# Token mixing, state-space convolution and a mixture-of-experts layer in one kernel

A Trainium2 kernel in raw Bass, and a series of changes to it. Each change is traced through the code, then its result is given.

The kernel runs in phases: token mixing, a state-space convolution, a router, experts and a combining step, with DRAM scratch tensors between them. In `phase_tokens` the tensor engine multiplies 64 pairs of batches, four pairs to a turn over 16 turns, into `ps_s` and then `ps_h`. The scalar engine copies each `ps_h[k]` into slot `k` of the four-slot buffer `h1`, the sync engine stores that slot to `h1_dram`, and the vector engine takes its statistics. One turn later the scalar engine normalises the slot from `h1` into `xn`, which the next phase reads. Counting semaphores such as `h1_ready`, `h1_stored[k]`, `norm_ready` and `norm_done` order the engines and the reuse of each slot.

## The inputs

The reference program's inputs, by name, type and shape:

~~~text
x: float32 [128, 125, 256]
L0_tok_Wv: float32 [256, 256]
L0_tok_bv: float32 [256]
L0_tok_Wo: float32 [256, 256]
L0_tok_bo: float32 [256]
L0_tok_decay_w: float32 [32]
L0_attn_log_dt: float32 [256]
L0_attn_log_A_real: float32 [256, 32]
L0_attn_A_imag: float32 [256, 32]
L0_attn_C: float32 [256, 32, 2]
L0_attn_D: float32 [256]
L0_ffn_rW1: float32 [256, 1024]
L0_ffn_rb1: float32 [1024]
L0_ffn_rW2: float32 [1024, 1024]
L0_ffn_rb2: float32 [1024]
L0_ffn_rW3: float32 [1024, 8]
L0_ffn_rb3: float32 [8]
L0_ffn_eW1: float32 [8, 256, 1024]
L0_ffn_eb1: float32 [8, 1024]
L0_ffn_eW2: float32 [8, 1024, 256]
L0_ffn_eb2: float32 [8, 256]
~~~

## The kernel

This version passes the check below. Parts that the changes do not touch are left out, as marked.

~~~python
from contextlib import ExitStack
import concourse.bass as bass
from concourse import mybir
F32 = mybir.dt.float32
F32R = mybir.dt.float32r
BF16 = mybir.dt.bfloat16
I32 = mybir.dt.int32
ALU = mybir.AluOpType
ACT = mybir.ActivationFunctionType
AX = mybir.AxisListType.X
P = 128
B, TIN, C = 128, 125, 256
T = TIN + 1
TAPS = 32
NM = 32
CC = C // P
HID = 1024
HC = HID // P
E = 8
CAP = int(T / E * 1.25)
SL = E * CAP
HSL = SL // 2
EPS = 1e-5
GB = 4
NG = B // GB
GT = GB * T
PAIRS = B // 2
STEP = 4
TURNS = PAIRS // STEP
LPAD = 256
HANKEL = 32
HANKEL_SLOTS = 4
# ... lines 33 to 35 left out
ROUND = 12582912.0
TWO_PI = 6.283185307179586
# ... lines 38 to 40 left out
PI_BELOW = 3.1415925
def wait(eng, sem, value):
    if isinstance(value, int) and value <= 0:
        return
    eng.wait_ge(sem, value)
def wait_apart(eng, sem, value, passed):
    wait(eng, sem, value)
    if not isinstance(value, int):
        eng.sem_inc(passed, 1)
class Chain:
    def __init__(self, eng, sem, base=0):
        self.eng, self.sem, self.base, self.n = eng, sem, base, 0
# ... lines 53 to 81 left out
RSTD_STEPS = 2 + 3 * 3
def load_hankel(eng, scratch, hankel, i, s):
    n = HANKEL // HANKEL_SLOTS
    rows = bass.AP(scratch["kern"].tensor, (i * HANKEL + s * n) * LPAD, [[1, T], [LPAD, n], [1, P]])
    eng.dma_start(hankel["rows"][:, s * n:(s + 1) * n, :], rows).then_inc(hankel["loaded"][s], 16)
def phase_tokens(nc, A, scratch, xn, hankel):
    h1_dram, kern_dram, taps_dram = scratch["h1"], scratch["kern"], scratch["taps"]
    with ExitStack() as ctx:
        def sb(name, shape, dt=F32):
            return ctx.enter_context(nc.sbuf_tensor(name, shape, dt))
        def sem(name):
            return ctx.enter_context(nc.semaphore(name))
        ident = sb("a_ident", [P, P])
        ones = sb("a_ones", [P, P])
        tap_row = sb("tap_row", [1, LPAD])
        tap_all = sb("tap_all", [P, TAPS])
        tap_sum = sb("tap_sum", [P, 1])
        conv_rev = sb("conv_rev", [TIN, T])
        conv = sb("conv", [TIN, T])
        wv = sb("wv", [P, CC, C])
        wo = sb("wo", [P, CC, C])
        woT = sb("woT", [P, CC, C])
        bv = sb("bv", [P, CC])
        bv_sum = sb("bv_sum", [P, CC])
        bv_rows = sb("bv_rows", [P, CC, T])
        bo_row = sb("bo_row", [1, C])
        PART = 32
        sel_f32 = sb("sel_f32", [2 * PART, T])
        sel = sb("sel", [2 * PART, T], F32R)
        bias = sb("bias", [2 * PART, 2, C], F32R)
        w_hi = sb("w_hi", [P, CC, C], F32R)
        w_lo = sb("w_lo", [P, CC, C], F32R)
        x_in = sb("x_in", [TIN, STEP, 2, C])
        s_hi = sb("s_hi", [P, STEP, 2 * CC * T], F32R)
        s_lo = sb("s_lo", [P, STEP, 2 * CC * T], F32R)
        h1 = sb("h1", [T, STEP, 2, C])
        stats = sb("stats", [T, 2 * STEP, 6])
        mv = sb("mv", [T, 2 * STEP, 2])
        var = sb("var", [T, 2 * STEP])
        rstd = sb("rstd", [T, 2 * STEP])
        newton = sb("newton", [T, 2 * STEP])
        shift = sb("shift", [T, 2 * STEP])
        far_space = ExitStack()
        def far(name, shape, dt=F32):
            return far_space.enter_context(nc.sbuf_tensor(name, shape, dt, side="right"))
        logs = far("logs", [P, 2 + CC * NM])
        exps = far("exps", [P, 2 + CC * NM])
        a_im = far("a_im", [P, CC, NM])
        c_in = far("c_in", [P, CC, NM, 2])
        d_skip = far("d_skip", [P, CC])
        s0 = far("s0", [P, 2 + CC * NM])
        s1 = far("s1", [P, 2 + CC * NM])
        s2 = far("s2", [P, 2 + CC * NM])
        s3 = far("s3", [P, 2 + CC * NM], I32)
        g = {n: far("g_" + n, [P, CC, NM]) for n in
             ("are", "xr", "yi", "mag", "sin", "cos", "zr", "zi", "den", "ir", "ii", "cr", "ci", "t", "u")}
        NA, NB = 8, 16
# ... lines 139 to 145 left out
        AH = NA // 4
# ... lines 147 to 150 left out
        hankel["rows"] = hankel["space"].enter_context(nc.sbuf_tensor("rows_in", [T, HANKEL, P], F32, side="right"))
        ps_s = [ctx.enter_context(nc.psum_tensor(f"ps_s{n}", [P, 512], F32)) for n in range(STEP)]
        ps_h = [ctx.enter_context(nc.psum_tensor(f"ps_h{n}", [P, 512], F32)) for n in range(STEP)]
        ps_w, ps_b = ps_h[0:CC], ps_h[CC]
        consts_made = sem("consts_made")
        taps_in = sem("taps_in")
# ... lines 157 to 171 left out
        x_loaded = [sem(f"x_loaded{k}") for k in range(STEP)]
        h1_stored = [sem(f"h1_stored{k}") for k in range(STEP)]
        conv_done = sem("conv_done")
        s_hi_ready = sem("s_hi_ready")
        s_lo_ready = sem("s_lo_ready")
        proj_done = sem("proj_done")
        h1_ready = sem("h1_ready")
        stats_done = sem("stats_done")
        aggr_done = sem("aggr_done")
        rstd_chain = sem("rstd_chain")
        norm_ready = sem("norm_ready")
        norm_done = sem("norm_done")
        sel_made = sem("sel_made")
        passed_act = sem("a_passed_act")
        passed_dve = sem("a_passed_dve")
        def load_x(sp, u, k):
            for t in (slice(0, 112), slice(112, TIN)):
                sp.dma_start(x_in[t, k], A["x"][bass.ds(2 * u, 2), t].rearrange("b t c -> t b c"))\
                  .then_inc(x_loaded[k], 16)
        block = ctx.enter_context(nc.Block())
        @block.sync
        def _(sp):
            sp.dma_start(wo[:], A["L0_tok_Wo"].rearrange("(k p) n -> p k n", p=P)).then_inc(weights_in, 16)
            sp.dma_start(wv[:], A["L0_tok_Wv"].rearrange("(k p) n -> p k n", p=P)).then_inc(weights_in, 16)
            sp.dma_start(bo_row[:], A["L0_tok_bo"].rearrange("(a n) -> a n", a=1)).then_inc(weights_in, 16)
            sp.dma_start(tap_all[:], bass.AP(A["L0_tok_decay_w"].tensor, 0, [[0, P], [1, TAPS]]))\
              .then_inc(weights_in, 16)
            for k in range(STEP):
                load_x(sp, k, k)
            def turn(i, load=True, store=True):
                if load:
                    for k in range(STEP):
                        wait(sp, conv_done, i * STEP + k + 1)
                        load_x(sp, (i + 1) * STEP + k, k)
                if store:
                    for k in range(STEP):
                        v = (i - 1) * STEP + k
                        wait(sp, h1_ready, v + 1)
                        sp.dma_start(h1_dram[:, bass.ds(2 * v, 2), :], h1[:, k]).then_inc(h1_stored[k], 16)
            turn(0, store=False)
            with sp.Fori(1, TURNS - 1) as i:
                turn(i)
            sp.wait_ge(kern_out, 16)
            for s in range(HANKEL_SLOTS):
                load_hankel(sp, scratch, hankel, 0, s)
            turn(TURNS - 1, load=False)
            turn(TURNS, load=False)
            for k in range(STEP):
                sp.wait_ge(h1_stored[k], 16 * TURNS)
        @block.gpsimd
        def _(pool):
            pool.memset(tap_row[:], 0.0).then_inc(consts_made, 1)
            pool.memset(ident[:], 0.0).then_inc(setup_pool, 1)
            pool.memset(ones[:], 1.0).then_inc(consts_made, 1)
            pool.memset(sel_f32[:], 0.0).then_inc(sel_made, 1)
            pool.wait_ge(setup_pool, 1)
            pool.affine_select(out=ident[:], in_=ident[:], compare_op=ALU.not_equal, fill=1.0, base=0,
                               pattern=[[-1, P]], channel_multiplier=1).then_inc(consts_made, 1)
            pool.wait_ge(consts_made, 3)
            for n in range(2):
# ... lines 232 to 246 left out
            def wide(x, m):
                return x[:].rearrange("p g (o n) -> p g o n", o=1).to_broadcast((P, CC, m, NM))
# ... lines 249 to 278 left out
                    def v_of(x):
                        return x[:, c, :, :].rearrange("p (o b) n -> p o b n", o=1).to_broadcast((P, AH, NB, NM))
# ... lines 281 to 297 left out
        def _(act):
            act.dma_start(bv[:], A["L0_tok_bv"].rearrange("(c p) -> p c", p=P),
                          allow_slow_non_contiguous=True).then_inc(weights_in, 16)
            act.wait_ge(consts_made, 1)
            act.dma_start(tap_row[0:1, TIN - TAPS:TIN], A["L0_tok_decay_w"].rearrange("(a n) -> a n", a=1))\
               .then_inc(taps_in, 16)
            act.wait_ge(taps_in, 16)
            act.dma_start(taps_dram, tap_row[:]).then_inc(taps_out, 16)
            act.wait_ge(taps_out, 16)
            act.dma_start(conv_rev[:], bass.AP(taps_dram.tensor, 0, [[1, TIN], [1, T]])).then_inc(conv_in, 16)
            act.dma_start(logs[:, 0:2], A["L0_attn_log_dt"].rearrange("(c p) -> p c", p=P),
                          allow_slow_non_contiguous=True).then_inc(modes_in, 16)
            act.dma_start(logs[:, 2:2 + CC * NM].rearrange("p (c n) -> p c n", c=CC),
                          A["L0_attn_log_A_real"].rearrange("(c p) n -> p c n", p=P)).then_inc(modes_in, 16)
            act.dma_start(a_im[:], A["L0_attn_A_imag"].rearrange("(c p) n -> p c n", p=P)).then_inc(modes_in, 16)
            act.dma_start(c_in[:], A["L0_attn_C"].rearrange("(c p) n r -> p c n r", p=P)).then_inc(modes_in, 16)
            act.dma_start(d_skip[:], A["L0_attn_D"].rearrange("(c p) -> p c", p=P),
                          allow_slow_non_contiguous=True).then_inc(modes_in, 16)
            def normalise(i, k):
                if k == 0:
                    wait_apart(act, norm_ready, i + 1, passed_act)
                for j in range(2):
                    n = 2 * k + j
                    act.activation(xn[:, bass.ds(2 * (i * STEP + k) + j, 1), :].rearrange("p o c -> p (o c)"),
                                   h1[:, k, j], ACT.Identity, bias=shift[:, n:n + 1], scale=rstd[:, n:n + 1])\
                       .then_inc(norm_done, 1)
            def turn(i, conv=True, proj=True, norm=True):
                if conv:
                    for k in range(STEP):
                        u = i * STEP + k
                        act.wait_ge(conv_done, u + 1)
                        wait(act, proj_done, u - STEP + 1)
                        act.activation(s_hi[:, k], ps_s[k][:, 0:2 * CC * T], ACT.Copy).then_inc(s_hi_ready, 1)
                if norm:
                    normalise(i - 2, 0)
                for k in range(STEP):
                    if norm and k + 1 < STEP:
                        normalise(i - 2, k + 1)
                    if proj:
                        v = (i - 1) * STEP + k
                        act.wait_ge(proj_done, v + 1)
                        wait(act, norm_done, 2 * (v - STEP + 1))
                        wait(act, h1_stored[k], 16 * (i - 1))
                        act.copy(h1[:, k], ps_h[k][0:T, :].rearrange("p (b c) -> p b c", b=2)).then_inc(h1_ready, 1)
            turn(0, proj=False, norm=False)
            act.wait_ge(angles_ready, 1)
            act.activation(g["sin"][:], g["yi"][:], ACT.Sin).then_inc(sines_ready, 1)
            act.activation(g["cos"][:], g["t"][:], ACT.Sin).then_inc(sines_ready, 1)
            turn(1, norm=False)
            with act.Fori(2, TURNS) as i:
                turn(i)
            turn(TURNS, conv=False)
            turn(TURNS + 1, conv=False, proj=False)
        @block.vector
        def _(dve):
            ch = Chain(dve, setup)
            dve.wait_ge(weights_in, 80)
            ch.step(dve.reduce_sum(tap_sum[:], tap_all[:], AX))
            ch.step(dve.tensor_scalar(bv_sum[:], bv[:], tap_sum[:, 0:1], None, ALU.mult))
            dve.wait_ge(consts_made, 3)
            for c in range(CC):
                ch.step(dve.tensor_scalar(bv_rows[:, c, :], ones[:, 0:T], bv_sum[:, c:c + 1], None, ALU.mult))
            dve.wait_ge(woT_done, 1)
            for c in range(CC):
                dve.tensor_copy(woT[:, c, :], ps_w[c][:, 0:C]).then_inc(woT_copied, 1)
# ... lines 363 to 369 left out
            for j in range(2):
                ch.step(dve.tensor_copy(bias[:, j], ps_b[0:2 * PART, 0:C]))
            for j in range(2):
                low = slice(PART, 2 * PART)
                ins = dve.tensor_tensor(bias[low, j], ps_b[low, 0:C], bias[low, j].bitcast(F32), ALU.subtract)
            ins.then_inc(weights_ready, 1)
            m = {n: x[:].rearrange("p c n -> p (c n)") for n, x in g.items()}
# ... lines 377 to 413 left out
                ch.step(dve.tensor_tensor(m["u"], m["u"], m["t"], ALU.add))
                c_re = c_in[:].rearrange("p c n r -> p (c n) r")[:, :, 0]
                c_im = c_in[:].rearrange("p c n r -> p (c n) r")[:, :, 1]
                ch.step(dve.tensor_tensor(m["cr"], m["den"], c_re, ALU.mult))
                ch.step(dve.tensor_tensor(m["t"], m["u"], c_im, ALU.mult))
                ch.step(dve.tensor_tensor(m["cr"], m["cr"], m["t"], ALU.subtract))
                ch.step(dve.tensor_scalar(m["cr"], m["cr"], 2.0, None, ALU.mult))
                ch.step(dve.tensor_tensor(m["ci"], m["den"], c_im, ALU.mult))
                ch.step(dve.tensor_tensor(m["t"], m["u"], c_re, ALU.mult))
                ch.step(dve.tensor_tensor(m["ci"], m["ci"], m["t"], ALU.add))
                dve.tensor_scalar(m["ci"], m["ci"], 2.0, None, ALU.mult).then_inc(modes_ready, 1)
            def turn(i, conv=True, proj=True):
                if conv:
                    for k in range(STEP):
                        u = i * STEP + k
                        dve.wait_ge(s_hi_ready, u + 1)
                        dve.tensor_tensor(s_lo[:, k], ps_s[k][:, 0:2 * CC * T], s_hi[:, k].bitcast(F32),
                                          ALU.subtract).then_inc(s_lo_ready, 1)
                if proj:
                    for k in range(STEP):
                        v = (i - 1) * STEP + k
                        dve.wait_ge(h1_ready, v + 1)
                        for j in range(2):
                            dve.bn_stats(stats[:, 2 * k + j, :], h1[:, k, j]).then_inc(stats_done, 1)
                    v = (i - 1) * STEP
                    wait_apart(dve, stats_done, 2 * (v + STEP), passed_dve)
                    for n in range(2 * STEP):
                        dve.bn_aggr(mv[:, n, :], stats[:, n, :]).then_inc(aggr_done, 1)
                    dve.wait_ge(aggr_done, 2 * (v + STEP))
                    wait(dve, norm_done, 2 * v)
                    ch = Chain(dve, rstd_chain, (i - 1) * RSTD_STEPS)
                    rstd_steps(ch, dve, mv[:, :, 1], var[:], rstd[:], newton[:])
                    dve.scalar_tensor_tensor(shift[:], mv[:, :, 0], -1.0, rstd[:], ALU.mult, ALU.mult)\
                       .then_inc(norm_ready, 1)
            turn(0, proj=False)
            angles()
            turn(1)
            modes()
            with dve.Fori(2, TURNS) as i:
                turn(i)
            turn(TURNS, conv=False)
        @block.tensor
        def _(pe):
            pe.wait_ge(consts_made, 3)
            pe.wait_ge(weights_in, 80)
# ... lines 459 to 471 left out
            pe.wait_ge(weights_ready, 2)
            def turn(i, conv_=True, proj=True):
                if conv_:
                    for k in range(STEP):
                        u = i * STEP + k
                        pe.wait_ge(x_loaded[k], 32 * (i + 1))
                        wait(pe, s_lo_ready, u - STEP + 1)
                        for j in range(2):
                            for c in range(CC):
                                n = (j * CC + c) * T
                                last = pe.matmul(ps_s[k][:, n:n + T], x_in[:, k, j, c * P:(c + 1) * P], conv[:],
                                                 start=True, stop=True)
                        last.then_inc(conv_done, 1)
                if proj:
                    for k in range(STEP):
                        v = (i - 1) * STEP + k
                        wait(pe, s_lo_ready, v + 1)
                        wait(pe, h1_ready, v - STEP + 1)
                        pe.matmul(ps_h[k][0:T, :], sel[:], bias[:].rearrange("p b c -> p (b c)"), start=True, stop=False)
                        for j in range(2):
                            for c in range(CC):
                                n = (j * CC + c) * T
                                last = matmul3(pe, ps_h[k][0:T, j * C:(j + 1) * C], s_hi[:, k, n:n + T],
                                               s_lo[:, k, n:n + T], w_hi[:, c, :], w_lo[:, c, :], False,
                                               j == 1 and c == CC - 1)
                        last.then_inc(proj_done, 1)
            turn(0, proj=False)
            turn(1)
            with pe.Fori(2, TURNS) as i:
                turn(i)
            turn(TURNS, conv_=False)
def phase_states(nc, A, scratch, xn, hankel, raw1):
    CH = 4
    UNITS = 8
    TURNS_B = C // (CH * UNITS)
    LD = 2
    SLOTS = UNITS // LD
    assert UNITS * CH == HANKEL and SLOTS == HANKEL_SLOTS
    y_dram, rows_in, toep_loaded = scratch["y"], hankel["rows"], hankel["loaded"]
    with ExitStack() as ctx:
        toep = ctx.enter_context(nc.sbuf_tensor("toep", [T, UNITS * CH, T], F32))
        ps = [ctx.enter_context(nc.psum_tensor(f"ps_y{n}", [P, CH, P], F32)) for n in range(UNITS)]
        toep_ready = ctx.enter_context(nc.semaphore("toep_ready"))
        y_done = ctx.enter_context(nc.semaphore("y_done"))
        y_ready = ctx.enter_context(nc.semaphore("y_ready"))
        y_stored = ctx.enter_context(nc.semaphore("y_stored"))
        raw_in = ctx.enter_context(nc.semaphore("raw_in"))
        passed_dve = ctx.enter_context(nc.semaphore("b_passed_dve"))
        block = ctx.enter_context(nc.Block())
        def store_y(eng, half):
            c = slice(half * P, (half + 1) * P)
            for n in range(4):
                b = slice(n * B // 4, (n + 1) * B // 4)
                eng.dma_start(y_dram[:, b, c], xn[:, b, c]).then_inc(y_stored, 16)
        @block.sync
        def _(sp):
            def turn(i):
                for s in range(SLOTS):
                    wait(sp, toep_ready, (i - 1) * SLOTS + s + 1)
                    load_hankel(sp, scratch, hankel, i, s)
# ... lines 532 to 539 left out
        def _(dve):
            def turn(i):
                for s in range(SLOTS):
                    dve.wait_ge(toep_loaded[s], 16 * (i + 1))
                    wait_apart(dve, y_done, (i - 1) * UNITS + (s + 1) * LD, passed_dve)
                    h = slice(s * LD * CH, (s + 1) * LD * CH)
                    dve.tensor_copy(toep[:, h, :], rows_in[:, h, T - 1::-1]).then_inc(toep_ready, 1)
# ... lines 547 to 550 left out
        def _(pe):
            def turn(i):
                for n in range(UNITS):
                    if n % LD == 0:
                        pe.wait_ge(toep_ready, i * SLOTS + n // LD + 1)
                    wait(pe, y_ready, (i - 1) * UNITS + n + 1)
                    for c in range(CH):
                        h = (i * UNITS + n) * CH + c
                        last = pe.matmul(ps[n][0:T, c, :], toep[:, n * CH + c, :], xn[:, :, bass.ds(h, 1)].rearrange("p b o -> p (b o)"),
                                         start=True, stop=True)
                    last.then_inc(y_done, 1)
# ... lines 562 to 565 left out
        def _(act):
            def turn(i):
                for n in range(UNITS):
                    h = (i * UNITS + n) * CH
                    act.wait_ge(y_done, i * UNITS + n + 1)
                    act.copy(xn[:, :, bass.ds(h, CH)], ps[n][0:T].rearrange("p h b -> p b h")).then_inc(y_ready, 1)
            turn(0)
            with act.Fori(1, TURNS_B // 2) as i:
# ... lines 574 to 578 left out
def phase_router(nc, A, scratch, w, raw, place, gate):
    h1_dram, y_dram, h2_dram, rows_dram = scratch["h1"], scratch["y"], scratch["h2"], scratch["rows"]
    NT = HC
    RELU = 4
    MM = 4
    with ExitStack() as ctx:
        def sb(name, shape, dt=F32, side="left"):
            return ctx.enter_context(nc.sbuf_tensor(name, shape, dt, side=side))
        def sem(name):
            return ctx.enter_context(nc.semaphore(name))
        h1 = sb("c_h1", [T, GB, C])
        y = sb("c_y", [T, GB, C])
        h2 = sb("c_h2", [T, GB, C])
# ... lines 592 to 621 left out
        ps_m = [ctx.enter_context(nc.psum_tensor(f"ps_m{n}", [P, 512], F32)) for n in range(MM)]
        ps_x = [ctx.enter_context(nc.psum_tensor(f"ps_x{n}", [P, 512], F32)) for n in range(3)]
        ps_l = ps_x[2]
        ps_r = ctx.enter_context(nc.psum_tensor("ps_r", [P, 512], F32))
# ... lines 626 to 671 left out
        TILES = 2 * NT
        ROUTE_STEPS = 19
        PIECES = GB * CC
        def bank_of(piece):
            n = piece % 3 * SL
            return ps_x[piece // 3][:, n:n + SL]
# ... lines 678 to 690 left out
        def _(sp):
            def load(g):
                wait(sp, h2_ready, g)
                sp.dma_start(h1[:], h1_dram[:, bass.ds(g * GB, GB), :]).then_inc(h1_in, 16)
                sp.dma_start(y[:], y_dram[:, bass.ds(g * GB, GB), :]).then_inc(y_in, 16)
            def store_h2(g):
                wait(sp, h2_ready, g + 1)
                sp.dma_start(h2_dram[:, bass.ds(g * GB, GB), :], h2[:]).then_inc(h2_stored, 16)
            def store_rows(g):
                wait(sp, rows_copied, PIECES * (g + 1))
# ... lines 701 to 706 left out
            for name, dst in (("L0_ffn_rb1", w["rb1"]), ("L0_ffn_rb2", w["rb2"])):
                sp.dma_start(dst[:], A[name].rearrange("(k p) -> p k", p=P),
                             allow_slow_non_contiguous=True).then_inc(small_in, 16)
            sp.dma_start(w["rb3"][:], bass.AP(A["L0_ffn_rb3"].tensor, 0, [[0, P], [1, E]])).then_inc(small_in, 16)
            store_h2(0)
            load(1)
            store_h2(1)
            load(2)
            def turn(g):
                store_rows(g - 1)
                store_h2(g + 1)
                load(g + 2)
# ... lines 719 to 744 left out
        def _(act):
            def norm(g):
                wait(act, norm_ready, g + 1)
                wait(act, rest_ready, g)
                wait(act, xT_done, g)
                for b in range(GB):
                    act.activation(x2[:, b], h2[:, b], ACT.Identity, bias=shift[:, b:b + 1], scale=rstd[:, b:b + 1])\
                       .then_inc(norm_done, 1)
            def copy_xT(g):
                wait(act, xT_done, g + 1)
                for c in range(CC):
                    act.copy(xT_hi[:, c], ps_x[c][:, 0:GT]).then_inc(xT_hi_ready, 1)
            def relus(g, layer, tiles):
                bias = w["rb1"] if layer == 0 else w["rb2"]
                for t in tiles:
# ... lines 760 to 762 left out
                    act.activation(relu[:, t % RELU], ps_m[t % MM][:, 0:GT], ACT.Relu,
                                   bias=bias[:, t:t + 1]).then_inc(relu_done, 1)
            def copy_logT(g):
                wait(act, logT_done, g + 1)
                act.copy(logT[:], ps_l[0:2 * E, 0:GT]).then_inc(logT_copied, 1)
            def exps(g):
                wait(act, exp_ready, g + 1)
# ... lines 770 to 776 left out
            def part0(g):
                wait(act, rows_done, g)
                wait(act, norm_done, GB * (g + 1))
                act.copy(x2_part[0][:], x2[:]).then_inc(part0_ready, 1)
            def part1(g):
                wait(act, rest_ready, g + 1)
                act.copy(x2_part[1][:], x2_rest[:]).then_inc(part1_ready, 1)
            def turn(g, route=True, prep=True):
                relus(g, 0, range(NT))
                if route:
                    copy_logT(g - 1)
                relus(g, 1, [0])
                if route:
                    exps(g - 1)
                relus(g, 1, [1, 2, 3])
                if route:
                    copy_rows(g - 1)
                part0(g)
                relus(g, 1, [4])
                if prep:
                    norm(g + 1)
                part1(g)
                relus(g, 1, [5])
                if prep:
                    copy_xT(g + 1)
                relus(g, 1, [6, 7])
            def w2_high(chunks):
                for k in chunks:
                    act.wait_ge(raw2_in[k], 16)
                    act.copy(w["w2_hi"][:, k], raw["w2"][:, k]).then_inc(hi_done, 1)
            def before():
                act.copy(w["w1_hi"][:], raw["w1"][:]).then_inc(hi_done, 1)
                w2_high(range(3))
                norm(0)
                copy_xT(0)
                w2_high(range(3, HC))
                act.wait_ge(small_in, 64)
                act.copy(w["w3"][:, :, 0:E], raw3[:]).then_inc(hi_done, 1)
                act.wait_ge(w1_ready, 1)
            def after():
# ... lines 817 to 821 left out
        def _(dve):
            def stats_of(g):
                wait(dve, h1_in, 16 * (g + 1))
                wait(dve, y_in, 16 * (g + 1))
                wait(dve, h2_stored, 16 * g)
                wait(dve, norm_done, GB * g)
                dve.tensor_tensor(h2[:], h1[:], y[:], ALU.add).then_inc(h2_ready, 1)
                wait(dve, h2_ready, g + 1)
                for b in range(GB):
                    dve.bn_stats(stats[:, b, :], h2[:, b]).then_inc(stats_done, 1)
                wait_apart(dve, stats_done, GB * (g + 1), passed_dve)
                for b in range(GB):
                    dve.bn_aggr(mv[:, b, :], stats[:, b, :]).then_inc(aggr_done, 1)
                wait(dve, aggr_done, GB * (g + 1))
                ch = Chain(dve, prep_chain, g * RSTD_STEPS)
# ... lines 837 to 862 left out
            def over_e(x):
                return x[:].rearrange("p (b o) -> p b o", o=1).to_broadcast((T, GB, E))
# ... lines 865 to 902 left out
            def turn(g, route=True, prep=True):
                splits(g, 0, range(NT))
                splits(g, 1, [0])
                if route:
                    choose(g - 1)
                splits(g, 1, [1])
                if prep:
                    stats_of(g + 1)
                splits(g, 1, [2])
                if route:
                    slots(g - 1)
                splits(g, 1, [3])
                rest_of_x2(g)
                splits(g, 1, [4])
                part2(g)
                splits(g, 1, [5])
                if prep:
                    split_xT(g + 1)
                splits(g, 1, [6, 7])
# ... lines 922 to 939 left out
        def _(pe):
            def transpose_x2(g):
                wait(pe, norm_done, GB * (g + 1))
                wait(pe, rows_copied, PIECES * (g - 1))
                wait(pe, xT_ready, CC * g)
# ... lines 945 to 992 left out
            def turn(g, route=True, prep=True):
                layer(g, 0, range(NT))
                if route:
                    logits(g - 1)
                else:
                    pe.wait_ge(w2_ready, HC)
                    pe.wait_ge(w3_ready, 1)
                    pe.wait_ge(consts_ready, 4)
                layer(g, 1, [0])
                if route:
                    transpose_logits(g - 1)
                layer(g, 1, [1, 2])
                if route:
                    positions(g - 1)
                layer(g, 1, [3])
                if route:
                    gather(g - 1)
                layer(g, 1, [4, 5])
                if prep:
                    transpose_x2(g + 1)
                layer(g, 1, [6, 7])
# ... lines 1014 to 1023 left out
def phase_experts(nc, A, scratch, w):
    rows_dram, out_dram = scratch["rows"], scratch["slots"]
    SPT = 4
    TPE = -(-CAP // SPT)
    MM = 4
    RELU = 4
    N = SPT * B
    assert B == P and N == 512
    def slots_of(j):
        return min(SPT, CAP - j * SPT)
    with ExitStack() as ctx:
        def sb(name, shape, dt=F32):
            return ctx.enter_context(nc.sbuf_tensor(name, shape, dt))
        def sem(name):
            return ctx.enter_context(nc.semaphore(name))
# ... lines 1039 to 1054 left out
        ps_m = [ctx.enter_context(nc.psum_tensor(f"ps_d{n}", [P, 512], F32)) for n in range(MM)]
        ps_o = [ctx.enter_context(nc.psum_tensor(f"ps_o{n}", [P, 512], F32)) for n in range(SPT)]
# ... lines 1057 to 1083 left out
        def first_tile(c):
            return rows[:, c].rearrange("p (b s) -> p s b", s=CAP)[:, 0:SPT, :]
        def before(e, j):
            return (e, j - 1) if j else (e - 1, TPE - 1)
        @block.sync
        def _(sp):
# ... lines 1090 to 1095 left out
            def load_b2(e, q):
                sp.dma_start(b2[:, q], A["L0_ffn_eb2"][bass.ds(e, 1)].to_broadcast((P, C))).then_inc(b2_in[q], 16)
            def load_rows(e):
                wait(sp, x_ready, TPE * e)
# ... lines 1100 to 1111 left out
            def turn(i, first=False, last=False):
                for q in range(2):
                    e = 2 * i + q
                    for j in range(TPE):
                        if j == 0:
                            wait(sp, out_ready, (e - 1) * CAP)
                            load_b2(e, q)
                            if not (last and q == 1):
                                load_w(e + 1)
                        if not (first and q == 0 and j == 0):
                            store(*before(e, j))
                        if j == 3 and not (last and q == 1):
                            load_rows(e + 1)
# ... lines 1125 to 1157 left out
            def turn(i, first=False, last=False):
                for q in range(2):
                    for j in range(TPE):
                        if not (first and q == 0 and j == 0):
                            split_x(2 * i + q, j, q)
                        if j == 2 and not (last and q == 1):
                            split_w(2 * i + q + 1, 1 - q)
            in_turns(pool, turn)
        @block.scalar
        def _(act):
            for c in range(CC):
                act.wait_ge(first_in[c], 16)
                act.copy(w1_hi[0][:, c], w1_raw[:, c]).then_inc(first_hi, 1)
            act.wait_ge(b1_done, 1)
            act.copy(b1[:], ps_m[0][:, 0:E * HC]).then_inc(b1_ready, 1)
            act.wait_ge(rows_in, 16)
            for c in range(CC):
                act.copy(x_hi[0][:, c].rearrange("p (s b) -> p s b", s=SPT), first_tile(c)).then_inc(first_hi, 1)
            act.wait_ge(first_in[CC], 16)
            act.copy(w2_hi[0][:], w2_raw[:]).then_inc(first_hi, 1)
            act.wait_ge(b1_ready, 1)
            def turn(i, first=False, last=False):
                for q in range(2):
                    for j in range(TPE):
                        e, n = 2 * i + q, slots_of(j) * B
                        for t in range(HC):
                            m = (e * TPE + j) * HC + t
                            act.wait_ge(tile_done, m + 1)
                            wait_apart(act, lo_ready, m - RELU + 1, passed_act)
                            act.activation(relu[:, t % RELU, 0:n], ps_m[t % MM][:, 0:n], ACT.Relu,
                                           bias=b1[:, bass.ds(e * HC + t, 1)]).then_inc(relu_done, 1)
            in_turns(act, turn)
        @block.vector
# ... lines 1191 to 1207 left out
            def turn(i, first=False, last=False):
                for q in range(2):
                    for j in range(TPE):
                        e = 2 * i + q
                        splits(e, j, q)
                        if not (first and q == 0 and j == 0):
                            add_bias(*before(e, j), q if j else 1 - q)
# ... lines 1215 to 1228 left out
        def _(pe):
# ... lines 1230 to 1232 left out
            def layer1(e, j, q):
                n, s = slots_of(j) * B, (q * TPE + j) % 2
                wait(pe, x_ready, e * TPE + j + 1)
                if j == 0:
                    wait(pe, w_ready, 1 if isinstance(e, int) and e == 0 else 2 * (e + 1))
                for t in range(HC):
                    m = (e * TPE + j) * HC + t
# ... lines 1240 to 1261 left out
            def turn(i, first=False, last=False):
                for q in range(2):
                    for j in range(TPE):
                        e = 2 * i + q
                        layer1(e, j, q)
                        if not (first and q == 0 and j == 0):
                            layer2(*before(e, j), q if j else 1 - q)
            in_turns(pe, turn)
            layer2(E - 1, TPE - 1, 1)
def phase_combine(nc, scratch, w, place, gate, result):
    h2_dram, slots_dram = scratch["h2"], scratch["slots"]
    STEP_E = 4
    TURNS_E = NG // STEP_E
    with ExitStack() as ctx:
        def sb(name, shape, dt=F32):
            return ctx.enter_context(nc.sbuf_tensor(name, shape, dt))
        def sem(name):
            return ctx.enter_context(nc.semaphore(name))
# ... lines 1280 to 1285 left out
        ps_t = [[ctx.enter_context(nc.psum_tensor(f"ps_t{n}{h}", [P, 512], F32)) for h in range(2)] for n in range(2)]
        ps_c = [[ctx.enter_context(nc.psum_tensor(f"ps_c{n}{h}", [P, 512], F32)) for h in range(2)] for n in range(2)]
# ... lines 1288 to 1304 left out
        def _(sp):
            def load(g, k):
                for h in range(2):
                    rows = slots_dram[h * HSL:(h + 1) * HSL, bass.ds(g * GB, GB), :].rearrange("s b c -> s (b c)")
                    sp.dma_start(slots[:, k, h], rows).then_inc(slots_in[k], 16)
                sp.dma_start(h2[:, k], h2_dram[:, bass.ds(g * GB, GB), :]).then_inc(h2_in[k], 16)
            for k in range(STEP_E):
                load(k, k)
            def turn(i, load_next=True):
                for k in range(STEP_E):
                    g = i * STEP_E + k
                    wait(sp, out_ready, 2 * (g + 1))
                    sp.dma_start(result[bass.ds(g * GB, GB)].rearrange("b t c -> t b c"), out[:, k])\
                      .then_inc(out_stored[k], 16)
                    if load_next:
                        load(g + STEP_E, k)
# ... lines 1321 to 1327 left out
            def turn(i):
                for k in range(STEP_E):
                    g = i * STEP_E + k
                    span = bass.ds(g * GB * E, GB * E)
                    wait(pool, mixT_done, g - STEP_E + 1)
                    over = (T, GB * E, CAP)
                    wait(pool, hot_done, g + 1)
                    pool.tensor_tensor(mix[:, k], hot[:, k],
                                       gate[:, span].rearrange("p (n o) -> p n o", o=1).to_broadcast(over),
                                       ALU.mult).then_inc(mix_ready, 1)
# ... lines 1338 to 1342 left out
            def turn(i, mix=True, mixing=True):
                for k in range(STEP_E):
                    if mix:
                        g = i * STEP_E + k
                        wait(pe, mix_ready, g + 1)
                        wait(pe, mixT_ready, 2 * (g - 1))
                        for h in range(2):
                            for b in range(GB):
                                at = mix_at(k, b, h)
                                last = pe.transpose(ps_t[k % 2][h][0:HSL, b * T:(b + 1) * T], at, w["ident"][0:T, 0:T])
                        last.then_inc(mixT_done, 1)
                    if mixing:
                        g = (i - 1) * STEP_E + k
                        wait(pe, mixT_ready, 2 * (g + 1))
                        wait(pe, slots_in[k], 32 * i)
                        wait(pe, out_ready, 2 * (g - 1))
                        for b in range(GB):
                            for h in range(2):
                                last = pe.matmul(ps_c[k % 2][b // 2][0:T, b % 2 * C:(b % 2 + 1) * C],
                                                 mixT[:, k, h, b * T:(b + 1) * T], slots[:, k, h, b * C:(b + 1) * C],
                                                 start=(h == 0), stop=(h == 1))
                        last.then_inc(sum_done, 1)
            def mix_at(k, b, h):
                return mix[:, k, b * E + h * E // 2:b * E + (h + 1) * E // 2, :].rearrange("p e s -> p (e s)")
            in_turns(pe, turn)
        @block.scalar
        def _(act):
            def turn(i):
                for k in range(STEP_E):
                    g = i * STEP_E + k
                    wait(act, mixT_done, g + 1)
                    wait(act, sum_done, g - STEP_E + 1)
                    for h in range(2):
                        act.copy(mixT[:, k, h], ps_t[k % 2][h][0:HSL, 0:GT]).then_inc(mixT_ready, 1)
            turn(0)
            with act.Fori(1, TURNS_E) as i:
                turn(i)
# ... lines 1380 to 1386 left out
            def turn(i, mix=True, mixing=True, ahead=True):
                for k in range(STEP_E):
                    if mix and (ahead or k + 2 < STEP_E):
                        hot_of(i * STEP_E + k + 2, (k + 2) % STEP_E)
                    if mixing:
                        g = (i - 1) * STEP_E + k
                        dve.wait_ge(sum_done, g + 1)
                        wait(dve, h2_in[k], 16 * i)
                        wait(dve, out_stored[k], 16 * (i - 1))
                        for n in range(2):
                            dve.tensor_tensor(out[:, k, 2 * n:2 * n + 2],
                                              ps_c[k % 2][n][0:T, :].rearrange("p (b c) -> p b c", b=2),
                                              h2[:, k, 2 * n:2 * n + 2], ALU.add).then_inc(out_ready, 1)
# ... lines 1400 to 1407 left out
def build(nc, A, result):
    scratch = {
        "taps": nc.dram_tensor("taps_scratch", (1, LPAD), F32).ap(),
        "kern": nc.dram_tensor("kern_scratch", (C, LPAD), F32).ap(),
        "h1": nc.dram_tensor("h1_scratch", (T, B, C), F32).ap(),
        "y": nc.dram_tensor("y_scratch", (T, B, C), F32).ap(),
        "h2": nc.dram_tensor("h2_scratch", (T, B, C), F32).ap(),
        "rows": nc.dram_tensor("rows_scratch", (P, CC * E, B * CAP), F32).ap(),
        "slots": nc.dram_tensor("slots_scratch", (SL, B, C), F32).ap(),
    }
    with ExitStack() as ctx:
        def sb(name, shape, dt=F32):
            return ctx.enter_context(nc.sbuf_tensor(name, shape, dt))
        far_space = ExitStack()
        hankel = {"space": far_space, "loaded": [ctx.enter_context(nc.semaphore(f"toep_loaded{n}"))
                                                 for n in range(HANKEL_SLOTS)]}
        with nc.sbuf_tensor("xn", [T, B, C], F32) as xn:
            phase_tokens(nc, A, scratch, xn, hankel)
            raw = {"w1": far_space.enter_context(nc.sbuf_tensor("raw_w1", [P, CC, HID], F32, side="right"))}
            phase_states(nc, A, scratch, xn, hankel, raw["w1"])
            raw["w2"] = far_space.enter_context(nc.sbuf_tensor("raw_w2", [P, HC, HID], F32, side="right"))
# ... lines 1429 to 1433 left out
        with ExitStack() as router:
            def rsb(name, shape, dt=F32R):
                return router.enter_context(nc.sbuf_tensor(name, shape, dt))
# ... lines 1437 to 1443 left out
_INS = ["x", "L0_tok_Wv", "L0_tok_bv", "L0_tok_Wo", "L0_tok_bo", "L0_tok_decay_w", "L0_attn_log_dt",
        "L0_attn_log_A_real", "L0_attn_A_imag", "L0_attn_C", "L0_attn_D", "L0_ffn_rW1", "L0_ffn_rb1", "L0_ffn_rW2",
        "L0_ffn_rb2", "L0_ffn_rW3", "L0_ffn_rb3", "L0_ffn_eW1", "L0_ffn_eb1", "L0_ffn_eW2", "L0_ffn_eb2"]
def kernel(**inputs):
# ... lines 1448 to 1452 left out
    for name in _INS:
        a = _np.ascontiguousarray(inputs[name])
        arrays[f"in_{name}"] = a
        args[name] = nc.dram_tensor(f"in_{name}", a.shape, mybir.dt.from_np(a.dtype), kind="ExternalInput").ap()
    result = nc.dram_tensor("result", (B, T, C), F32, kind="ExternalOutput").ap()
# ... lines 1458 to 1461 left out
~~~

## The check

Each version is built for the chip and then run in the instruction-level simulator with its race detector on. The run must end, and the outputs must be finite and agree with the reference within bounds. A version can fail by a data race (a PSUM bank conflict among them), a semaphore race, a deadlock, NaN or inf, wrong values, a read of memory that it has not written, or a refusal by the build. The simulator fills memory that was never written with NaN and refuses most reads of bytes that still belong to an earlier tile.

## Change 1, to the kernel above

~~~diff
--- before.py
+++ after.py
@@ -114,7 +114,7 @@
         x_in = sb("x_in", [TIN, STEP, 2, C])
         s_hi = sb("s_hi", [P, STEP, 2 * CC * T], F32R)
         s_lo = sb("s_lo", [P, STEP, 2 * CC * T], F32R)
-        h1 = sb("h1", [T, STEP, 2, C])
+        h1 = xn
         stats = sb("stats", [T, 2 * STEP, 6])
         mv = sb("mv", [T, 2 * STEP, 2])
         var = sb("var", [T, 2 * STEP])
@@ -207,7 +207,8 @@
                     for k in range(STEP):
                         v = (i - 1) * STEP + k
                         wait(sp, h1_ready, v + 1)
-                        sp.dma_start(h1_dram[:, bass.ds(2 * v, 2), :], h1[:, k]).then_inc(h1_stored[k], 16)
+                        sp.dma_start(h1_dram[:, bass.ds(2 * v, 2), :], h1[:, bass.ds(2 * v, 2), :])\
+                          .then_inc(h1_stored[k], 16)
             turn(0, store=False)
             with sp.Fori(1, TURNS - 1) as i:
                 turn(i)
@@ -316,10 +317,11 @@
             def normalise(i, k):
                 if k == 0:
                     wait_apart(act, norm_ready, i + 1, passed_act)
+                wait_apart(act, h1_stored[k], 16 * (i + 1), passed_act)
                 for j in range(2):
                     n = 2 * k + j
-                    act.activation(xn[:, bass.ds(2 * (i * STEP + k) + j, 1), :].rearrange("p o c -> p (o c)"),
-                                   h1[:, k, j], ACT.Identity, bias=shift[:, n:n + 1], scale=rstd[:, n:n + 1])\
+                    b = xn[:, bass.ds(2 * (i * STEP + k) + j, 1), :].rearrange("p o c -> p (o c)")
+                    act.activation(b, b, ACT.Identity, bias=shift[:, n:n + 1], scale=rstd[:, n:n + 1])\
                        .then_inc(norm_done, 1)
             def turn(i, conv=True, proj=True, norm=True):
                 if conv:
@@ -328,17 +330,14 @@
                         act.wait_ge(conv_done, u + 1)
                         wait(act, proj_done, u - STEP + 1)
                         act.activation(s_hi[:, k], ps_s[k][:, 0:2 * CC * T], ACT.Copy).then_inc(s_hi_ready, 1)
-                if norm:
-                    normalise(i - 2, 0)
-                for k in range(STEP):
-                    if norm and k + 1 < STEP:
-                        normalise(i - 2, k + 1)
-                    if proj:
+                for k in range(STEP + 1):
+                    if proj and k < STEP:
                         v = (i - 1) * STEP + k
-                        act.wait_ge(proj_done, v + 1)
-                        wait(act, norm_done, 2 * (v - STEP + 1))
-                        wait(act, h1_stored[k], 16 * (i - 1))
-                        act.copy(h1[:, k], ps_h[k][0:T, :].rearrange("p (b c) -> p b c", b=2)).then_inc(h1_ready, 1)
+                        wait_apart(act, proj_done, v + 1, passed_act)
+                        act.copy(h1[:, bass.ds(2 * v, 2), :], ps_h[k][0:T, :].rearrange("p (b c) -> p b c", b=2))\
+                           .then_inc(h1_ready, 1)
+                    if norm and k > 0:
+                        normalise(i - 2, k - 1)
             turn(0, proj=False, norm=False)
             act.wait_ge(angles_ready, 1)
             act.activation(g["sin"][:], g["yi"][:], ACT.Sin).then_inc(sines_ready, 1)
@@ -432,9 +431,10 @@
                 if proj:
                     for k in range(STEP):
                         v = (i - 1) * STEP + k
-                        dve.wait_ge(h1_ready, v + 1)
+                        wait_apart(dve, h1_ready, v + 1, passed_dve)
                         for j in range(2):
-                            dve.bn_stats(stats[:, 2 * k + j, :], h1[:, k, j]).then_inc(stats_done, 1)
+                            b = h1[:, bass.ds(2 * v + j, 1), :].rearrange("p o c -> p (o c)")
+                            dve.bn_stats(stats[:, 2 * k + j, :], b).then_inc(stats_done, 1)
                     v = (i - 1) * STEP
                     wait_apart(dve, stats_done, 2 * (v + STEP), passed_dve)
                     for n in range(2 * STEP):
~~~

The change makes `h1` a name for `xn`, so tokens are copied, stored and normalised in place there, with the `h1_stored[k]` wait placed inside `normalise`. Two things are to be checked: whether `bn_stats` has finished reading a slice of `xn` before `normalise` overwrites it, and whether `h1_stored[k]` reaching the awaited value can only mean that the store of that same slice has landed.

The vector engine's `turn` issues `bn_stats` on eight slices, passes `wait_apart(dve, stats_done, 2 * (v + STEP), passed_dve)`, and then runs `bn_aggr` and the step that increments `norm_ready`. `normalise(i - 2, 0)` waits for `norm_ready` at `i - 1`, the count raised by the turn that read those same slices. The statistics are complete before the overwrite.

`h1_stored[0]` gains 16 from the store of pair 0 and 16 from that of pair 4. In scalar turn 2, iteration `k = 0` copies pair 4; `h1_ready` reaches 5 and releases pair 4's store. Iteration `k = 1` then enters `normalise(0, 0)` and waits for `h1_stored[0]` at 16, with both stores able to be in flight.

By the Trainium skill (DMA: Bandwidth & Descriptors), 126 rows use 14 engines and the sequencer adds the other 2 at once. Pair 0 can give 2 + 12 and pair 4 its 2: that is 16 with two engines of pair 0 unfinished. The step from 16 to 32 is unordered against this wait, so it identifies no store.

Verdict: it fails with a semaphore race.

Result: the version failed with a semaphore race.

~~~text
SemaphoreRace: SP (I-168) increments semaphore 125:h1_stored0 from 16 to 32 and is not ordered after Activation (I-654)'s wait for it >= 16, which can be met by SP (I-168) (incremented it to 16) and also by this update: on hardware the wait may pass after either.
~~~

## Change 2, to the kernel above

~~~diff
--- before.py
+++ after.py
@@ -316,10 +316,11 @@
             def normalise(i, k):
                 if k == 0:
                     wait_apart(act, norm_ready, i + 1, passed_act)
+                wait_apart(act, h1_stored[k], 16 * (i + 1), passed_act)
                 for j in range(2):
                     n = 2 * k + j
-                    act.activation(xn[:, bass.ds(2 * (i * STEP + k) + j, 1), :].rearrange("p o c -> p (o c)"),
-                                   h1[:, k, j], ACT.Identity, bias=shift[:, n:n + 1], scale=rstd[:, n:n + 1])\
+                    b = xn[:, bass.ds(2 * (i * STEP + k) + j, 1), :].rearrange("p o c -> p (o c)")
+                    act.activation(b, b, ACT.Identity, bias=shift[:, n:n + 1], scale=rstd[:, n:n + 1])\
                        .then_inc(norm_done, 1)
             def turn(i, conv=True, proj=True, norm=True):
                 if conv:
~~~

The change makes the activation in `normalise` read and write the same slice of `xn`, after a new wait on `h1_stored[k]`, while `h1` remains a separate buffer. Two things are to be checked: whether each slice of `xn` holds its token values before `normalise` reads it, and whether the store that the new `h1_stored[k]` wait counts can always be issued without `normalise` having run.

The scalar engine's copy still reads `act.copy(h1[:, k], ps_h[k][0:T, :]...)`, and `h1` is still `sb("h1", [T, STEP, 2, C])`, an allocation apart from `xn`. `build` opens `xn` with `nc.sbuf_tensor("xn", [T, B, C], F32)` immediately before calling `phase_tokens`. The tokens of pair 0 therefore land in `h1[:, 0]`. In turn 2, `normalise(0, 0)` takes `b = xn[:, bass.ds(0, 1), :]` as its input, and the first writer of that slice is this same activation. It reads 126 rows of 256 floats before they have been written. There `rstd` and `shift` would be applied to whatever the slice held instead of tokens.

The new wait asks in turn `i` for `h1_stored[k]` at `16 * (i - 1)`. Store `i - 1` of slot `k` follows the copy in turn `i - 1`, which needs only `normalise` calls up to `i - 3`, all earlier on the scalar queue. The store can always be issued, so the wait ends and the read of unwritten `xn` is reached.

Verdict: it reads memory that it has not written, or goes out of bounds.

Result: the version read memory that it had not written, or went out of bounds.

~~~text
RuntimeError: Attempt to read data for sbuf tensor xn (id: 6) accessed memory that's uninitialized
~~~

## Change 3, to the kernel above

~~~diff
--- before.py
+++ after.py
@@ -114,7 +114,7 @@
         x_in = sb("x_in", [TIN, STEP, 2, C])
         s_hi = sb("s_hi", [P, STEP, 2 * CC * T], F32R)
         s_lo = sb("s_lo", [P, STEP, 2 * CC * T], F32R)
-        h1 = sb("h1", [T, STEP, 2, C])
+        h1 = xn
         stats = sb("stats", [T, 2 * STEP, 6])
         mv = sb("mv", [T, 2 * STEP, 2])
         var = sb("var", [T, 2 * STEP])
@@ -207,7 +207,8 @@
                     for k in range(STEP):
                         v = (i - 1) * STEP + k
                         wait(sp, h1_ready, v + 1)
-                        sp.dma_start(h1_dram[:, bass.ds(2 * v, 2), :], h1[:, k]).then_inc(h1_stored[k], 16)
+                        sp.dma_start(h1_dram[:, bass.ds(2 * v, 2), :], h1[:, bass.ds(2 * v, 2), :])\
+                          .then_inc(h1_stored[k], 16)
             turn(0, store=False)
             with sp.Fori(1, TURNS - 1) as i:
                 turn(i)
@@ -318,8 +319,8 @@
                     wait_apart(act, norm_ready, i + 1, passed_act)
                 for j in range(2):
                     n = 2 * k + j
-                    act.activation(xn[:, bass.ds(2 * (i * STEP + k) + j, 1), :].rearrange("p o c -> p (o c)"),
-                                   h1[:, k, j], ACT.Identity, bias=shift[:, n:n + 1], scale=rstd[:, n:n + 1])\
+                    b = xn[:, bass.ds(2 * (i * STEP + k) + j, 1), :].rearrange("p o c -> p (o c)")
+                    act.activation(b, b, ACT.Identity, bias=shift[:, n:n + 1], scale=rstd[:, n:n + 1])\
                        .then_inc(norm_done, 1)
             def turn(i, conv=True, proj=True, norm=True):
                 if conv:
@@ -328,17 +329,16 @@
                         act.wait_ge(conv_done, u + 1)
                         wait(act, proj_done, u - STEP + 1)
                         act.activation(s_hi[:, k], ps_s[k][:, 0:2 * CC * T], ACT.Copy).then_inc(s_hi_ready, 1)
-                if norm:
-                    normalise(i - 2, 0)
-                for k in range(STEP):
-                    if norm and k + 1 < STEP:
-                        normalise(i - 2, k + 1)
-                    if proj:
+                for k in range(STEP + 1):
+                    if norm and k < STEP:
+                        wait_apart(act, h1_stored[k], 16 * (i - 1), passed_act)
+                    if proj and k < STEP:
                         v = (i - 1) * STEP + k
-                        act.wait_ge(proj_done, v + 1)
-                        wait(act, norm_done, 2 * (v - STEP + 1))
-                        wait(act, h1_stored[k], 16 * (i - 1))
-                        act.copy(h1[:, k], ps_h[k][0:T, :].rearrange("p (b c) -> p b c", b=2)).then_inc(h1_ready, 1)
+                        wait_apart(act, proj_done, v + 1, passed_act)
+                        act.copy(h1[:, bass.ds(2 * v, 2), :], ps_h[k][0:T, :].rearrange("p (b c) -> p b c", b=2))\
+                           .then_inc(h1_ready, 1)
+                    if norm and k > 0:
+                        normalise(i - 2, k - 1)
             turn(0, proj=False, norm=False)
             act.wait_ge(angles_ready, 1)
             act.activation(g["sin"][:], g["yi"][:], ACT.Sin).then_inc(sines_ready, 1)
@@ -432,9 +432,10 @@
                 if proj:
                     for k in range(STEP):
                         v = (i - 1) * STEP + k
-                        dve.wait_ge(h1_ready, v + 1)
+                        wait_apart(dve, h1_ready, v + 1, passed_dve)
                         for j in range(2):
-                            dve.bn_stats(stats[:, 2 * k + j, :], h1[:, k, j]).then_inc(stats_done, 1)
+                            b = h1[:, bass.ds(2 * v + j, 1), :].rearrange("p o c -> p (o c)")
+                            dve.bn_stats(stats[:, 2 * k + j, :], b).then_inc(stats_done, 1)
                     v = (i - 1) * STEP
                     wait_apart(dve, stats_done, 2 * (v + STEP), passed_dve)
                     for n in range(2 * STEP):
~~~

The change makes `h1` a name for `xn`, normalises in place, and from turn 2 on waits on `h1_stored[k]` before each copy out of `ps_h[k]`. Two things are to be checked: whether that wait covers the store reading the slice that `normalise` later overwrites, in every turn, and whether `proj_done`, `h1_ready` and `norm_done` still let every engine advance with copies ahead of `normalise`.

In scalar turn `i`, iteration `k` waits for `h1_stored[k]` at `16 * (i - 1)`, and iteration `k + 1` runs `normalise(i - 2, k)`. Store `i - 1` on that semaphore belongs to pair `(i - 2) * STEP + k`, exactly the pair overwritten. Store `i` needs the `h1_ready` increment of the copy after the wait, so one store at most is in flight per semaphore. Turn 16 waits for 240 and turn 17 for 256, which is all 16 stores. `norm_ready` also puts `bn_stats` before the overwrite.

A copy in turn `i` waits for `proj_done`, which needs `s_lo_ready` from vector turn `i - 1` and `h1_ready` from scalar turn `i - 1`. `normalise(i - 2, 0)` needs `norm_ready` at `i - 1` from vector turn `i - 1`, and that turn needs `norm_done` at `8 * (i - 2)`, completed in scalar turn `i - 1`. Vector turn `i` needs `8 * (i - 1)`, supplied by scalar turn `i`. Every dependence points to earlier work, so all engines advance, and each pair has its own slice of `xn`.

Verdict: it passes the check.

Result: the version passed the check.
